# A change to a kernel

A Trainium2 kernel in Tile for eight cores. Each change is traced through the code before it is run; then its result is given, and at the end why.

## The inputs

From the reference program:

~~~python
kernel_name = 'mk_adj_resnorm_d4_adj_r2_6e0825'
~~~

The reference program's inputs, by name, type and shape, before any split over the cores:

~~~text
x: bfloat16 [8, 1024, 64]
adj: bfloat16 [1024, 1024]
L0_gnn_H: bfloat16 [1024, 64]
L0_gnn_W: bfloat16 [64, 64]
L0_gnn_W_ind: bfloat16 [64, 64]
L0_gnn_a_node: bfloat16 [64]
L0_gnn_a_gn: bfloat16 [64]
L0_gnn_a_ge: bfloat16 [64]
L0_gnn_fcW: bfloat16 [64, 128]
L0_gnn_fcb: bfloat16 [128]
L0_gnn_av: bfloat16 [128]
L1_gnn_Wh: bfloat16 [8, 64, 128]
L1_gnn_bh: bfloat16 [8, 128]
L1_gnn_W_out: bfloat16 [1024, 64]
L1_gnn_b_out: bfloat16 [64]
L2_gnn_intervention_value: bfloat16 [1, 64]
L2_gnn_W1: bfloat16 [64, 128]
L2_gnn_b1: bfloat16 [64]
L2_gnn_W2: bfloat16 [64, 64]
L2_gnn_b2: bfloat16 [64]
L3_gnn_W: bfloat16 [64, 64]
L3_gnn_a: bfloat16 [128]
~~~

## The kernel

This version passes the check below. Parts that the changes do not touch are left out, as marked.

~~~python
import numpy as np
import ml_dtypes
import concourse.bass as bass
import concourse.tile as tile
from concourse import mybir
F32 = mybir.dt.float32
BF = mybir.dt.bfloat16
ACT = mybir.ActivationFunctionType
ALU = mybir.AluOpType
AX = mybir.AxisListType
_N_CORES = 8
_GROUPS = [list(range(8))]
_SLOTS = 12
_NEG = -1.0e30
def input_shard_spec():
    return {"x": (("core_a", "core_b", "hbm"), None, None)}
def _windows():
    w = (1.0 + np.arange(1024)) ** -0.5
    w = w / w.mean()
    p = np.clip(0.00390625 * w[:, None] * w[None, :], 0.0, 1.0)
    np.fill_diagonal(p, 1.0)
    pg = np.stack([1.0 - np.prod(1.0 - p[g * 64:(g + 1) * 64], axis=0) for g in range(16)])
# ... lines 23 to 37 left out
_NB, _NBG, _LO, _WID, _TOP, _OFF, _SLT = _windows()
_WMAX = max(128, max(max(w) for w in _WID[:4]))
_OKN = 651
_ALL = 127.5
def _constants():
    idx = np.arange(128)
    tri = np.tile(np.triu(np.ones((64, 64), np.float32)), (2, 1))
    tris = np.triu(np.ones((128, 128), np.float32), 1)
    triu = np.triu(np.ones((128, 128), np.float32))
    cneg = np.zeros((128, 128), np.float32)
    for par in range(2):
        cneg[par * 64:par * 64 + 63, par * 64 + 63] = -1.0
    iota = np.tile(np.arange(256, dtype=np.float32), (128, 1))
# ... lines 51 to 60 left out
def kernel(tc, ins, outs):
    _emit(tc, ins, outs, None)
def _emit(tc, ins, outs, dbg):
    nc = tc.nc
    V, S, G, T = nc.vector, nc.scalar, nc.gpsimd, nc.tensor
    def mm(out, lhsT, rhs, start=True, stop=True):
        return T.matmul(out, lhsT, rhs, start=start, stop=stop, skip_group_check=True)
    from contextlib import ExitStack
    with ExitStack() as ctx:
# ... lines 70 to 73 left out
        def pa(name):
            return pp.tile([128, 1024], F32, name=name, tag="A", bufs=2)
        def pb(shape, name, dt=F32):
            return pp.tile(shape, dt, name=name, tag="B", bufs=3)
        def pc_(shape, name, dt=F32):
            return pp.tile(shape, dt, name=name, tag="C", bufs=1)
        home = {}
        def sb(shape, name, dt=BF, tag=None, pool=wp):
            tag = tag or name
            return home.setdefault(tag, pool).tile(shape, dt, name=name, tag=tag)
        def cb(shape, name, dt=BF, tag=None):
            return sb(shape, name, dt, tag, cp)
# ... lines 86 to 89 left out
        def cc(k, p0=0, p1=128):
            a, b = coff[k]
            return cst[p0:p1, a:b]
        def load(shape, name, src, eng=None, dt=BF):
            t_ = cb(shape, name, dt)
            (eng or nc.sync).dma_start(out=t_[:], in_=src)
            return t_
# ... lines 97 to 100 left out
        nc.sync.dma_start(out=eye[:], in_=eye_d[:, :])
        I128 = eye[:]
        I64 = eye[0:64, 0:64]
        xn = load([128, 8, 64], "xn", ins["x"][0, :, :].rearrange("(t p) f -> p t f", p=128))
# ... lines 105 to 122 left out
        lod = nc.inline_tensor(np.tile(np.concatenate([np.array(_LO, np.float32).T.reshape(-1),
# ... lines 124 to 129 left out
        nc.gpsimd.dma_start(out=fcW[64:128, :], in_=ins["L0_gnn_fcW"][:, :])
        adjT = cb([128, 8, 1024], "adjT")
        QQ = cb([128, 8, 2, 8, 64], "QQ")
        for mt in range(8):
            nc.sync.dma_start_transpose(out=adjT[:, mt, :], in_=ins["adj"][:, mt * 128:(mt + 1) * 128])
        rep_d = nc.inline_tensor(np.tile(np.eye(64), (1, 8)).astype(ml_dtypes.bfloat16), name="krep")
        for hf in range(2):
# ... lines 137 to 150 left out
        a3 = load([64, 2], "a3", ins["L3_gnn_a"][:].rearrange("(o p) -> p o", p=64), nc.gpsimd)
        ones = cb([128, 128], "ones")
        G.memset(ones[:], 1.0)
        okt = cb([128, _OKN], "okt")
        okn = [0]
        def okay(src, op, val, eng=None):
            sh = list(src.shape)
            n = int(np.prod(sh[1:]))
            o = okt[0:sh[0], okn[0]:okn[0] + n]
            if len(sh) == 3:
                o = o.rearrange("p (a b) -> p a b", a=sh[1])
            elif len(sh) == 4:
                o = o.rearrange("p (a b c) -> p a b c", a=sh[1], b=sh[2])
            (eng or G).tensor_scalar(o, src, val, None, op)
            okn[0] += n
# ... lines 166 to 173 left out
        def layernorm(pre, outs_, parts=2, ordered=False):
            n = 8 // parts
            for i in range(parts):
                c = slice(i * n, i * n + n)
                st = rp.tile([128, n, 6], F32, name="ln_st", tag="ln_st")
                ag = rp.tile([128, n, 2], F32, name="ln_ag", tag="ln_ag")
# ... lines 180 to 183 left out
                lnv = rp.tile([128, n], F32, name="ln_ln", tag="ln_ln")
                with tc.issue_after(rstd_i.ins) if ordered and i else ExitStack():
                    S.activation(lnv[:], ag[:, :, 1], ACT.Ln, bias=eps[:])
                rstd = rp.tile([128, n], F32, name="ln_rstd", tag="ln_rstd")
                rstd_i = S.activation(rstd[:], lnv[:], ACT.Exp, scale=-0.5)
                cent = rp.tile([128, n, 64], F32, name="ln_cent", tag="ln_cent")
# ... lines 190 to 193 left out
        for t in range(8):
            T.transpose(ps[:, t * 128:(t + 1) * 128], xn[:, t, :], I128)
        xT = cb([64, 1024], "xT")
        S.activation(xT[:], ps[:], ACT.Copy)
        maskN = cb([128, 8, 2, 64], "maskN")
        V.tensor_scalar(maskN[:, :, 0, :], Hn[:], 0.0, None, ALU.is_gt)
        V.tensor_copy(maskN[:, :, 1, :], maskN[:, :, 0, :])
        ps = pb([128, 512], "ps_mT", BF)
        for t in range(8):
            T.transpose(ps[(t // 4) * 64:(t // 4) * 64 + 64, (t % 4) * 128:(t % 4) * 128 + 128], maskN[:, t, 0, :], I128)
        maskP = cb([128, 512], "maskP")
        V.tensor_copy(maskP[:], ps[:])
        ps = pb([64, 64], "ps_wt", BF)
        T.transpose(ps[:], Wx[:, 0:64], I64)
        WT = cb([64, 64], "WT")
# ... lines 209 to 213 left out
        bg.__enter__()
        pct = pc_([128, 8, 16], "ps_cnt")
        for t in range(8):
            for mt in range(8):
                mm(pct[:, mt, t * 2:t * 2 + 2], adjN[:, t, mt * 128:(mt + 1) * 128], cc("half"))
        mem = sb([128, 8, 16], "mem")
        V.tensor_scalar(mem[:], pct[:], 1.0, None, ALU.min)
        prk_ = pc_([128, 8, 16], "ps_rank")
        for mt in range(8):
            mm(prk_[:, mt, :], cc("triu"), mem[:, mt, :], start=mt == 0, stop=False)
        for mt in range(7):
            mm(prk_[:, mt + 1:8, :], ones[:], mem[:, mt:mt + 1, :].to_broadcast([128, 7 - mt, 16]), start=False)
        key = sb([128, 8, 16], "rkey", F32)
        V.tensor_tensor(key[:], prk_[:], mem[:], ALU.mult)
# ... lines 228 to 232 left out
        LN = cb([128, 2, _SLT], "LN")
# ... lines 234 to 242 left out
        def selectors(t):
            W = max(_WID[t])
# ... lines 245 to 255 left out
            for mt in range(8):
                W = _WID[t][mt]
# ... lines 258 to 278 left out
        hN = cb([128, 8, 65], "hN")
        S.activation(hN[:].rearrange("p (a t) f -> p a t f", a=2)[:, :, :, 0:64], phv[:, :, :, 0:64], ACT.Copy)
        hw = sb([128, 8, 65], "hw")
        V.tensor_tensor(hw[:, :, 0:64].rearrange("p (a t) f -> p a t f", a=2), phv[:, :, :, 0:64],
# ... lines 283 to 300 left out
        yN = cb([128, 8, 65], "yN")
        S.activation(yN[:, :, 0:64], psy[:], ACT.Copy)
        G.memset(yN[:, :, 64:65], 1.0)
        keyP = cb([128, 512], "keyP")
# ... lines 305 to 308 left out
        ps = pb([64, 128], "ps_heT", BF)
        T.transpose(ps[:], heN[:], I128)
        gej = sb([128, 64], "gej", F32)
        V.tensor_tensor(gej[:], aggn[:, 1, :], age[:], ALU.mult)
        heT = sb([64, 128], "heT")
        S.activation(heT[:], ps[:], ACT.Copy)
        gef = sb([128, 1], "gef", F32)
        V.reduce_sum(gef[:], gej[:], axis=AX.X)
# ... lines 317 to 366 left out
        for t in range(4):
            pe_gate = T.transpose(ps[:, t * 128:(t + 1) * 128], OHe[:, t, :, :].rearrange("p a e -> p (a e)"), I128)
        S.activation(OHs[:, 3, :], ps[:], ACT.Copy)
        OHp = cb([128, 128, 8], "OHp")
        bg = tc.high_priority(-300)
# ... lines 372 to 374 left out
        g2.__enter__()
        ps = pc_([128, 8, 64], "ps_whT", BF)
        for h in range(8):
            T.transpose(ps[:, h, :], Wh[:, h, :], I64)
        WhT = cb([128, 8, 64], "WhT")
        S.activation(WhT[:], ps[:], ACT.Copy)
        psb = pc_([128, 8], "ps_bh", BF)
        T.transpose(psb[:], bh[:], eye[0:8, 0:8])
        W0 = sb([128, 8, 2, 64], "W0", BF, "G1")
# ... lines 384 to 387 left out
        V.tensor_copy(Wb[:, :, :, 63], psb[:, :, None].to_broadcast([128, 8, 2]))
        ps = pc_([128, 8, 64], "ps_A")
        for h in range(8):
            mm(ps[:, h, :], W0[:, h, :, :].rearrange("p a f -> p (a f)"), W0[:, h, 0, :])
        A2 = cb([128, 8, 64], "A2")
        S.activation(A2[:], ps[:], ACT.Copy)
        Wp2 = cb([128, 8, 128], "Wp2")
        ps = pc_([128, 8, 128], "ps_wp", BF)
        for h in range(8):
            T.transpose(ps[:, h, :], Wb[:, h, :, :].rearrange("p a f -> p (a f)"), I128)
        S.activation(Wp2[:], ps[:], ACT.Copy)
        ps = pc_([128, 8, 64], "ps_B2")
        for h in range(8):
            mm(ps[:, h, :], Wb[:, h, :, :].rearrange("p a f -> p (a f)"), Wo[:, h, :])
        B2 = cb([128, 8, 64], "B2")
        S.activation(B2[:], ps[:], ACT.Copy, scale=0.01)
        def gather(out, t, lhs, bk, swap=False):
            started = set()
            for mt in range(8):
                W = _WID[t][mt]
                for hf in range(2):
                    lo = _LO[2 * t + hf][mt]
                    x0, x1_ = max(lo, bk * 512), min(lo + W, bk * 512 + 512)
                    if x0 < x1_:
                        o = (64 - hf * 64) if swap else hf * 64
                        mm(out[o:o + 64, x0 - bk * 512:x1_ - bk * 512], lhs(mt, hf),
                           Sel[t][mt][hf][:, x0 - lo:x1_ - lo], start=hf not in started, stop=False)
                        started.add(hf)
        def neg(t):
            for bk in range((_NB[t] + 3) // 4):
                pn = pc_([128, 512], "ps_N")
                gather(pn, t, lambda mt, hf: adjT[:, mt, t * 128 + hf * 64:t * 128 + hf * 64 + 64], bk, True)
                for hf in range(2):
                    r = slice(64 - hf * 64, 128 - hf * 64)
                    n = min(_TOP[2 * t + hf] - bk * 512, 512)
                    o = _OFF[t] + bk * 512
                    if n > 0:
                        S.activation(LN[r, hf, o:o + n], pn[r, 0:n], ACT.Identity, scale=-_NEG, bias=negc[r, :])
# ... lines 426 to 433 left out
        for hf in range(2):
            r = slice(hf * 64, hf * 64 + 64)
            mm(plv[:, hf, :, 0:3], I128, hN[:, hf * 4:hf * 4 + 4, 64:65].to_broadcast([128, 4, 3]), stop=False)
            for t in range(4):
                mm(plv[:, hf, t, 3:4], OHn[:, :, hf * 4 + t], hN[:, hf * 4 + t, 64:65], start=False, stop=False)
# ... lines 439 to 447 left out
        U = cb([128, 8, 65, 4], "U")
# ... lines 449 to 452 left out
        for t2 in range(4):
            pD = pa("ps_D")
            pDv = pD[:].rearrange("p (a b k f) -> p a b k f", a=2, b=2, k=4)
            for a in range(2):
                t = t2 * 2 + a
                r = slice((t // 4) * 64, (t // 4) * 64 + 64)
                mm(pDv[:, a, 0, 0:3, :], I128, hN[:, t:t + 1, 0:64].to_broadcast([128, 3, 64]), stop=False)
                mm(pDv[:, a, 0, 3, :], OHn[:, :, t], hN[:, t, 0:64], start=False, stop=False)
                for k in range(4):
# ... lines 462 to 464 left out
            DA = rp.tile([128, 2, 2, 64, 4], BF, name="DA", tag="P", bufs=3)
            after = tc.issue_after(E_i[t2 - 2].ins) if t2 >= 2 else ExitStack()
            with after:
                S.activation(DA[:].rearrange("p a b f k -> p (a b) k f"), pDv.rearrange("p a b k f -> p (a b) k f"),
                             ACT.Copy)
            z = rp.tile([128, 2, 64, 4], BF, name="z", tag="z")
            V.tensor_tensor(z[:], DA[:, :, 0], beta[:, tq, None, :].to_broadcast([128, 2, 64, 4]), ALU.mult)
            V.tensor_tensor(z[:], z[:], DA[:, :, 1], ALU.add)
            E = rp.tile([128, 2, 64, 4], BF, name="E", tag="E")
# ... lines 474 to 481 left out
        for hf in range(2):
            for k in range(3):
                mm(pgv[:, hf], I128, U[:, hf * 4:hf * 4 + 4, :, k], start=k == 0, stop=False)
            for t in range(4):
                mm(pgv[:, hf, t, :], OHp[:, :, hf * 4 + t], U[:, hf * 4 + t, :, 3], start=False)
# ... lines 487 to 489 left out
        for t in range(8):
            o = pin[:, (t // 4) * 512 + (t % 4) * 65:(t // 4) * 512 + (t % 4) * 65 + 65]
            for mt in range(8):
                mm(o, adjT[:, mt, t * 128:(t + 1) * 128], yN[:, mt, :], start=mt == 0, stop=mt == 7)
        pinv = pin[:].rearrange("p (a b) -> p a b", a=2)[:, :, 0:260].rearrange("p a (t f) -> p a t f", t=4)
        deg = sb([128, 8], "deg", F32)
# ... lines 496 to 503 left out
        def pair_attention(pair, tables):
# ... lines 505 to 507 left out
            for a in range(2):
                c = slice(a * 512, a * 512 + 512)
                for t in range(a * 4, a * 4 + 4):
                    T.transpose(ps[:, t * 128:(t + 1) * 128], pair[:, t, :, :].rearrange("p a f -> p (a f)"), I128)
                V.tensor_copy(pairT[:, c], ps[:, c])
                pk = pa("ps_att")
# ... lines 514 to 554 left out
        def turn(a):
            for t in range(a * 4, a * 4 + 4):
                for hf in range(2):
                    r = slice(hf * 64, hf * 64 + 64)
                    g = T.transpose(ps[r, t, :], xa[r, t, :], eye[r, hf * 64:hf * 64 + 64])
            V.tensor_copy(xaX[:, a * 4:a * 4 + 4, :], ps[:, a * 4:a * 4 + 4, :])
            return g
        def query(t):
            pq = pb([128, 8, 64], "ps_q")
            for h in range(8):
                for hf in range(2):
                    r = slice(hf * 64, hf * 64 + 64)
                    mm(pq[r, h, :], A2[r, h, :], xaX[r, t, :], start=h == 0, stop=False)
            prod = rp.tile([128, 8, 64], BF, name="prod", tag="prod")
            V.tensor_tensor(prod[:], pq[:], xaX[:, t:t + 1, :].to_broadcast([128, 8, 64]), ALU.mult)
            g = mm(pq[:].rearrange("p h j -> p (h j)"), cc("cneg"), prod[:].rearrange("p h j -> p (h j)"), start=False)
            S.activation(QQ[0:64, t, 0, :, :], pq[0:64, :, :], ACT.Copy)
            V.tensor_copy(QQ[64:128, t, 1, :, :], pq[64:128, :, :])
            return g
        Vs = cb([128, _SLT // 128, 2, 64], "Vs")
        def keys(t):
            keys_x(t)
            keys_v(t)
        def keys_x(t):
            for bk in range((_NB[t] + 3) // 4):
                px = pc_([128, 512], "ps_x")
                gather(px, t, lambda mt, hf: xa[:, mt, :], bk)
                for hf in range(2):
                    r = slice(hf * 64, hf * 64 + 64)
                    n = min(_TOP[2 * t + hf] - bk * 512, 512)
                    o = _OFF[t] + bk * 512
                    if n > 0:
                        V.tensor_copy(LN[r, hf, o:o + n], px[r, 0:n])
        def keys_v(t):
            lst = [(b, hf) for b in range(_NB[t]) for hf in range(2) if b < _NBG[2 * t + hf]]
            for c in range(0, len(lst), 8):
                part = lst[c:c + 8]
                pv = pb([128, 8, 64], "ps_V")
                for i, (b, hf) in enumerate(part):
                    mm(pv[:, i, :], LN[:, hf, _OFF[t] + b * 128:_OFF[t] + (b + 1) * 128], eye[:, hf * 64:hf * 64 + 64])
                o = (_OFF[t] // 128) * 2 + c
                g = V.tensor_copy(Vs[:].rearrange("p b a f -> p (b a) f")[:, o:o + len(part), :], pv[:, 0:len(part), :])
            return g
# ... lines 598 to 614 left out
        def scores(t, u):
            pS = pa("ps_S")
            for i, (hf, b) in enumerate(u):
                q = slice(_OFF[t] + b * 128, _OFF[t] + (b + 1) * 128)
                mm(pS[:, i * 512:(i + 1) * 512], LN[:, hf, q], QQ[:, t, hf, :, :].rearrange("p h j -> p (h j)"))
            P = rp.tile([128, 1024], BF, name="P", tag="P", bufs=3)
            n = len(u) * 512
            S.activation(P[:, 0:n], pS[:, 0:n], ACT.Exp)
            return P
        def values(t, u, last, P):
            first = t not in pU
            if first:
                pU[t] = pb([128, 4, 2, 64], "ps_U")
            for i, (hf, b) in enumerate(u):
                for hp in range(4):
                    mm(pU[t][:, hp, hf, :], P[:, i * 512 + hp * 128:i * 512 + hp * 128 + 128],
                       Vs[:, _OFF[t] // 128 + b, hf, :], start=first and i == 0 and hp == 0, stop=False)
        def hidden(t):
            pu = pU.pop(t)
            V.reciprocal(rhA[:, t], pu[:, :, :, 63])
            un = rp.tile([128, 4, 2, 64], BF, name="un", tag="z")
            V.tensor_tensor(un[:], pu[:], rhA[:, t, :, :, None].to_broadcast([128, 4, 2, 64]), ALU.mult)
            pt = pb([128, 512], "ps_uT", BF)
            for hp in range(4):
                T.transpose(pt[:, hp * 128:hp * 128 + 128], un[:, hp, :, :].rearrange("p a f -> p (a f)"), I128)
            ut = rp.tile([128, 8, 64], BF, name="ut", tag="E")
            V.tensor_copy(ut[:].rearrange("p h j -> p (h j)"), pt[:])
            return t, ut
        def hidden2(t, ut):
# ... lines 644 to 649 left out
            R = rp.tile([128, 8, 2, 64], BF, name="R", tag="R", bufs=2)
# ... lines 651 to 662 left out
        HK = cb([66, 1024], "HK", BF, "OHn")
        HQ = cb([66, 1024], "HQ", BF, "OHp")
        G.memset(V2[:, :, 64:65], 1.0)
        G.memset(HK[64:66, :], 1.0)
        def out_prologue(t0, t1):
# ... lines 668 to 673 left out
            hx = rp.tile([128, n, 66], BF, name="hx", tag="prod")
            S.activation(hx[:, :, 0:64], hb[:, t0:t1, :], ACT.Copy)
            V.tensor_scalar(hx[:, :, 64], c2, -1.0, None, ALU.mult)
            V.scalar_tensor_tensor(hx[:, :, 65], c2, -1.0, hx[:, :, 64], ALU.mult, ALU.subtract)
            ps = pb([66, n * 128], "ps_hT", BF)
            for t in range(n):
                T.transpose(ps[:, t * 128:(t + 1) * 128], hx[:, t, :], I128)
            V.tensor_copy(HK[0:64, cols], ps[0:64, :])
            S.activation(HQ[:, cols], ps[:], ACT.Copy)
            V.tensor_tensor(V2[:, t0:t1, 0:64], hb[:, t0:t1, :], bo[:, None, :].to_broadcast([128, n, 64]), ALU.add)
        def out_scores(nh, m2):
            pS = pa("ps_S2")
            cols = slice(nh * 512, nh * 512 + 512)
            for i in range(2):
                mt = 2 * m2 + i
                mm(pS[:, i * 512:i * 512 + 512], HK[:, mt * 128:(mt + 1) * 128], HQ[:, cols], stop=False)
                mm(pS[:, i * 512:i * 512 + 512], I128, negT[:, mt, cols], start=False)
            P = rp.tile([128, 2, 512], BF, name="P", tag="P", bufs=3)
            S.activation(P[:].rearrange("p a b -> p (a b)"), pS[:], ACT.Exp)
            return nh, m2, P
        pO = {}
        def out_values(nh, m2, P):
            if nh not in pO:
                pO[nh] = pb([128, 4, 65], "ps_O")
            for i in range(2):
                mt = 2 * m2 + i
                for t in range(4):
                    mm(pO[nh][:, t, :], P[:, i, t * 128:(t + 1) * 128], V2[:, mt, :],
                       start=m2 == 0 and i == 0 and t == 0, stop=mt == 7)
        def keep_warm(n):
            pw = pc_([128, 512], "ps_warm")
            for _ in range(n):
                mm(pw[:], I128, adjT[:, 0, 0:512])
        ro = sb([128, 8], "ro", F32)
        oo = sb([128, 8, 64], "oo", F32, "fb")
        pre1 = sb([128, 8, 64], "pre1", F32, "pre")
        def out_finish(a):
            c = slice(a * 4, a * 4 + 4)
            V.reciprocal(ro[:, c], pO[a][:, :, 64])
            V.tensor_tensor(oo[:, c, :], pO[a][:, :, 0:64], ro[:, c, None].to_broadcast([128, 4, 64]), ALU.mult)
            V.scalar_tensor_tensor(oo[:, c, :], oo[:, c, :], 0.01, oo[:, c, :], ALU.mult, ALU.max)
            V.tensor_tensor(pre1[:, c, :], oo[:, c, :], x1[:, c, :], ALU.add)
# ... lines 716 to 718 left out
        hid = None
        def finish_hidden():
            hidden2(*hid)
            for at, a, b in ((4, 0, 4), (6, 4, 7), (7, 7, 8)):
                if hid[0] == at:
                    out_prologue(a, b)
        for i, (t, u, last) in enumerate(units):
            P = scores(t, u)
            if last and nk < 8:
                keys(nk)
                query(nk)
                if nk in (4, 5):
                    neg(nk + 2)
                nk += 1
            if pend is not None:
                values(*pend)
                if hid is not None:
                    finish_hidden()
                    hid = None
                if pend[2]:
                    hid = hidden(pend[0])
            pend = (t, u, last, P)
            if i == 0:
                keys(1)
                query(1)
                neg(3)
        with tc.high_priority(-50), tc.issue_after(v0_gate.ins):
            for mt in range(8):
                V.tensor_scalar(negT[:, mt, :], adjT[:, mt, :], 1.0, 1e15, ALU.subtract, ALU.mult)
        Db = []
        with tc.issue_after(xa_gate.ins):
            for n, tag in ((3, "sel0"), (2, "sel1"), (2, "sel2"), (1, "sel4")):
                d = cb([128, n, 1024], "bin" + tag, BF, tag)
                for i in range(n):
                    m = len(Db)
                    G.tensor_tensor(d[:, i, :], negT[:, m, :], adjT[:, m, :], ALU.mult)
                    Db.append(d[:, i, :])
        early = [out_scores(0, 0), out_scores(0, 1)]
        values(*pend)
        if hid is not None:
            finish_hidden()
        hid = hidden(7)
        finish_hidden()
        with tc.issue_after(xa_gate.ins), tc.issue_after(xx_gate.ins):
            W1d = cb([64, 2, 2, 64], "W1d")
            V.tensor_copy(W1d[:], W1[:].rearrange("p (k f) -> p k f", k=2)[:, :, None, :].to_broadcast([64, 2, 2, 64]))
            V.tensor_copy(W2[:, 1, :], W2[:, 0, :])
            ps = pc_([128, 3, 64], "ps_l2T", BF)
            T.transpose(ps[:, 0, :], W1d[:, 0, :, :].rearrange("p a f -> p (a f)"), I64)
            T.transpose(ps[:, 1, :], W1d[:, 1, :, :].rearrange("p a f -> p (a f)"), I64)
            T.transpose(ps[:, 2, :], W2[:].rearrange("p a f -> p (a f)"), I64)
            L2T = cb([128, 3, 64], "L2T")
            V.tensor_copy(L2T[:], ps[:])
            b2r = cb([64, 128], "b2r")
            V.tensor_copy(b2r[:], b2[:].to_broadcast([64, 128]))
            ps = pc_([128, 4, 64], "ps_l2M")
            mm(ps[:, 0, :], W2[:].rearrange("p a f -> p (a f)"), L2T[0:64, 0, :])
            mm(ps[:, 1, :], W2[:].rearrange("p a f -> p (a f)"), L2T[0:64, 1, :])
            mm(ps[:, 2, :], b2r[:], L2T[0:64, 1, :])
            mm(ps[0:64, 3, 0:1], L2T[0:64, 0, :], b2[:])
            mm(ps[64:128, 3, 0:1], L2T[0:64, 0, :], b2[:])
            L2M = cb([128, 2, 64], "L2M")
            V.tensor_copy(L2M[:], ps[:, 0:2, :])
            uc = cb([128, 64], "uc", F32)
            V.tensor_copy(uc[:], ps[:, 2, :])
            b1f = cb([128, 1], "b1f", F32)
            V.tensor_copy(b1f[:], b1[:])
            b1e = cb([128, 1], "b1e", F32)
            V.tensor_tensor(b1e[:], ps[:, 3, 0:1], b1f[:], ALU.add)
            a3r = cb([64, 128], "a3r")
            V.tensor_copy(a3r[:], a3[:, 0:1].to_broadcast([64, 128]))
            ps3 = pc_([64, 64], "ps_w3T", BF)
            T.transpose(ps3[:], W3[:], I64)
            ps = pc_([64, 129], "ps_w3")
            mm(ps[:, 0:128], W3[:], a3r[:])
            mm(ps[:, 128:129], W3[:], a3[:, 1:2])
            W3T = cb([64, 66], "W3T")
            V.tensor_copy(W3T[:, 0:64], ps3[:])
            V.tensor_copy(W3T[:, 64:65], ps[:, 128:129])
            V.tensor_copy(W3T[:, 65:66], ps[:, 0:1])
            wa3 = cb([64, 128], "wa3")
            V.tensor_copy(wa3[:], ps[:, 0:128])
        with tc.high_priority(-200), tc.issue_after(xa_gate.ins):
            kw = sb([128, 8, 16], "kw", F32, "pd_")
            G.tensor_tensor(kw[:], key[:], lot[:, 128:256].rearrange("p (a g) -> p a g", g=16), ALU.subtract)
            okay(kw[:], ALU.is_le, 0.0)
            km = sb([128, 8, 16], "km", F32, "ps_")
            G.tensor_tensor(km[:], key[:], mem[:], ALU.mult)
            G.tensor_tensor(km[:], km[:], mem[:], ALU.subtract)
            okay(km[:], ALU.is_ge, 0.0)
            okay(we[:], ALU.is_lt, 1e25)
            okay(rden[:], ALU.is_lt, 1e25)
            okay(rden[:], ALU.is_gt, 1e-25)
            okay(wb, ALU.is_lt, 1e25)
            okay(rdn[:], ALU.is_lt, 1e25)
            okay(rdn[:], ALU.is_gt, 1e-25)
            okay(top[:], ALU.is_le, 128.0)
        seq = [(0, 2), (0, 3), (1, 0), (1, 1), (1, 2), (1, 3)]
        for nh, m2 in seq:
            cur = out_scores(nh, m2)
            out_values(*early.pop(0))
            early.append(cur)
            if (nh, m2) == (1, 1):
                out_finish(0)
        for e in early:
            out_values(*e)
        out_finish(1)
        pbin = pc_([128, 512], "ps_bin")
        def fill(n):
            for _ in range(n):
                mm(pbin[:, 192:512], I128, adjT[:, 0, 0:320], start=False, stop=False)
        def binary(i0, i1):
            for i in range(i0, i1):
                dd = Db[i // 8][:, (i % 8) * 128:(i % 8 + 1) * 128]
                mm(pbin[:, 0:128], dd, dd, start=i == 0, stop=i == 63)
        binary(0, 24)
        for t in range(8):
            for h2 in range(4):
                for hf in range(2):
                    o = 128 + t * 8 + h2 * 2 + hf
                    mm(pbin[:, o:o + 1], QQ[:, t, hf, 2 * h2:2 * h2 + 2, :].rearrange("p h j -> p (h j)"),
                       eye[:, hf * 64 + 63:hf * 64 + 64], start=False, stop=False)
        pre = pre1
        x2 = cb([128, 8, 64], "x2", F32)
        xb2 = cb([128, 8, 64], "xb2")
        layernorm(pre[:], [(V, xb2[:]), (G, x2[:])])
        if dbg is not None and "x2" in dbg:
            nc.sync.dma_start(out=dbg["x2"][:, :].rearrange("(t p) f -> p t f", p=128), in_=x2[:])
        x2c_i, v_i = [None], [None]
        def layer2(x2, xb2):
            ps = pb([128, 1024], "ps_x2T", BF)
            vT = cb([128, 1024], "vT", BF, "xT")
            x2c = cb([128, 8, 64], "x2c", F32)
            x2c_i[0] = G.tensor_tensor(x2c[:], x2[:], b2B[:, None, :].to_broadcast([128, 8, 64]), ALU.add)
            hT = [None, None]
            for step in range(3):
                ph = [pb([128, 256], "ps_h2") for _ in range(2)]
                u = rp.tile([128, 2, 2, 2, 64], BF, name="u", tag="z")
                def gathered(tiles, c, first=False, last=False):
                    for i, mt in enumerate(tiles):
                        for hf in range(2):
                            st = first if isinstance(first, bool) else first[hf]
                            mm(ph[c][hf * 64:hf * 64 + 64, :], u[:, (mt % 4) // 2, mt // 4, mt % 2, :],
                               adjT[:, mt, hf * 512 + c * 256:hf * 512 + c * 256 + 256],
                               start=st and i == 0, stop=last and i == len(tiles) - 1)
                def rectified(c):
                    hT[c] = rp.tile([128, 256], BF, name="hT", tag="E")
                    S.activation(hT[c][:], ph[c][:], ACT.Relu, bias=(b1f if step == 0 else b1e)[:])
                if step == 0:
                    pua = pa("ps_u")
                    pu = [pua[:, k * 512:k * 512 + 256].rearrange("p (t f) -> p t f", t=4) for k in range(2)]
                    for a in range(2):
                        cols = slice(a * 512, a * 512 + 512)
                        own = slice(a * 64, a * 64 + 64)
                        for t in range(a * 4, a * 4 + 4):
                            for k in range(1 + a):
                                T.transpose(ps[k * 64:k * 64 + 64, t * 128:(t + 1) * 128], xb2[:, t, :], I128)
                        fill((0, 0)[a])
                        rows = slice(0, 64 + 64 * a)
                        V.tensor_copy(vT[rows, cols], ps[rows, cols])
                        if a == 0:
                            V.tensor_copy(vT[0:64, 0:1], iv[:])
                        for t in range(a * 4, a * 4 + 4):
                            mm(pu[a][:, t % 4, :], vT[0:64, t * 128:(t + 1) * 128], L2T[0:64, 1, :])
                        fill((0, 0)[a])
                        V.tensor_copy(u[:, :, a].rearrange("p q t f -> p q (t f)"),
                                      pu[a].rearrange("p (q t) f -> p q (t f)", q=2))
                        for c in range(2):
                            mm(ph[c][own, :], L2T[own, 0, :], vT[own, a * 512 + c * 256:a * 512 + c * 256 + 256],
                               start=a == 0, stop=False)
                        for c in range(2):
                            gathered(range(a * 4, a * 4 + 4), c, (False, a == 0), a == 1)
                            if a == 1:
                                rectified(c)
                else:
                    hs = list(hT)
                    for q in range(2):
                        pua = pa("ps_u")
                        for t in range(2):
                            for k in range(2):
                                r = slice(k * 64, k * 64 + 64)
                                mm(pua[:, k * 512 + t * 64:k * 512 + t * 64 + 64], hs[q][r, t * 128:t * 128 + 128],
                                   L2M[r, 1, :])
                        V.tensor_tensor(u[:, q], pua[:].rearrange("p (k c) -> p k c", k=2)[:, :, 0:128].rearrange(
                            "p k (t f) -> p k t f", t=2), uc[:, None, None, :].to_broadcast([128, 2, 2, 64]), ALU.add)
                        for k in range(2):
                            r = slice(k * 64, k * 64 + 64)
                            mm(ph[q][r, :], L2M[r, 0, :], hs[q][r, :], start=q == 0, stop=False)
                        for c in range(2):
                            gathered([q * 2, q * 2 + 4, q * 2 + 1, q * 2 + 5], c, q == 0 and c == 1, q == 1)
                            if q == 1:
                                rectified(c)
            pvs = [pb([128, 4, 64], "ps_v") for _ in range(2)]
            for q in range(2):
                for t in range(2):
                    for k in range(2):
                        r = slice(k * 64, k * 64 + 64)
                        v_i[0] = mm(pvs[k][:, q * 2 + t, :], hT[q][r, t * 128:t * 128 + 128], L2T[r, 2, :])
            pre = sb([128, 8, 64], "pre2", F32, "pre")
            for a in range(2):
                V.tensor_tensor(pre[:, a * 4:a * 4 + 4, :], pvs[a][:], x2c[:, a * 4:a * 4 + 4, :], ALU.add)
            return pre
        pre = layer2(x2, xb2)
        with tc.issue_after(v_i[0].ins):
            binary(24, 64)
        bin_ = sb([128, 128], "bin_", F32, "pd_")
        with tc.high_priority(-100):
            V.tensor_tensor(bin_[:], pbin[:, 0:128], I128, ALU.mult)
            okay(bin_[:], ALU.is_le, 0.0)
        xb3 = cb([128, 8, 64], "xb3", BF, "maskP")
        layernorm(pre[:], [(V, xb3[:])])
        if dbg is not None and "x3" in dbg:
            d3 = sb([128, 8, 64], "d3", F32, "fc")
            V.tensor_copy(d3[:], xb3[:])
            nc.sync.dma_start(out=dbg["x3"][:, :].rearrange("(t p) f -> p t f", p=128), in_=d3[:])
        ps = pb([64, 1024], "ps_x3T", BF)
        x3T = cb([64, 1024], "x3T", BF, "maskN")
        pe1 = pa("ps_e1")
        R3 = sb([128, 1024], "R3")
        pwh = pa("ps_wh")
        pwv = pwh[:].rearrange("p (a b) -> p a b", a=2)[:, :, 0:264].rearrange("p a (t f) -> p a t f", t=4)
        for a in range(2):
            c = slice(a * 512, a * 512 + 512)
            for t in range(a * 4, a * 4 + 4):
                T.transpose(ps[:, t * 128:(t + 1) * 128], xb3[:, t, :], I128)
            fill((0, 0)[a])
            V.tensor_copy(x3T[:, c], ps[:, c])
            for t in range(a * 4, a * 4 + 4):
                mm(pwv[:, a, t % 4, :], x3T[:, t * 128:(t + 1) * 128], W3T[:])
            mm(pe1[:, c], wa3[:], x3T[:, c])
            fill((0, 0)[a])
        E2 = sb([128, 8], "E2", F32)
        S.activation(E2[:].rearrange("p (a t) -> p a t", a=2), pwv[:, :, :, 64], ACT.Exp)
        for a in range(2):
            c = slice(a * 512, a * 512 + 512)
            S.activation(R3[:, c], pe1[:, c], ACT.Exp, scale=0.8)
        F2 = sb([128, 8], "F2", F32)
        S.activation(F2[:].rearrange("p (a t) -> p a t", a=2), pwv[:, :, :, 64], ACT.Exp, scale=0.2)
        nF2 = sb([128, 8], "nF2", F32)
        V.tensor_scalar(nF2[:], F2[:], -1.0, None, ALU.mult)
        e12 = sb([128, 2, 4, 2], "e12", F32)
        S.activation(e12[:], pwv[:, :, :, 64:66], ACT.Square)
        okay(e12[:], ALU.is_lt, 900.0)
        with tc.high_priority(-400):
            okay(rhA[:].rearrange("p t a b -> p t (a b)"), ALU.is_lt, 1e31)
            okay(rhA[:].rearrange("p t a b -> p t (a b)"), ALU.is_gt, 1e-30)
            okay(c2A[:], ALU.is_gt, 30.0)
            okay(ro[:], ALU.is_lt, 1e20)
            okay(ro[:], ALU.is_gt, 1e-30)
            ccs = sb([128, 64], "ccs", F32, "gej")
            S.activation(ccs[:], pbin[:, 128:192], ACT.Copy)
            okay(ccs[:], ALU.is_lt, -30.0)
        Wh3 = sb([128, 8, 65], "Wh3")
        G.memset(Wh3[:, :, 64:65], 1.0)
        V.tensor_copy(Wh3[:, :, 0:64].rearrange("p (a t) f -> p a t f", a=2), pwv[:, :, :, 0:64])
        FW = sb([128, 8, 65], "FW", BF, "keyN")
        G.tensor_tensor(FW[:], Wh3[:], F2[:, :, None].to_broadcast([128, 8, 65]), ALU.mult)
        px = pb([128, 8, 64], "ps_x3r", BF)
        x3v = x3T[:].rearrange("f (p t) -> f t p", t=8)
        for t in range(8):
            T.transpose(px[:, t, :], x3v[:, t, :], I64)
        x3r = sb([128, 8, 64], "x3r", F32, "fd")
        with tc.high_priority(-60):
            S.activation(x3r[:], px[:], ACT.Copy)
        pO = [pb([128, 4, 65], "ps_O3") for _ in range(2)]
        split = {1: G, 3: G, 5: V, 7: V}
        order = [0, 2, 4, 1, 5, 6, 3, 7]
        Ps = {}
        for mt in (1, 3, 5, 7):
            Ps[mt] = sb([128, 1024], f"P3_{mt}", BF, {1: "pairT", 3: "R2", 5: "G1", 7: "G2"}[mt])
            S.activation(Ps[mt][:], R3[:], ACT.Relu, scale=E2[:, mt:mt + 1], bias=nF2[:, mt:mt + 1])
            if split[mt] is G:
                G.tensor_tensor(Ps[mt][:], Ps[mt][:], adjT[:, mt, :], ALU.mult)
        first = True
        for mt in (1, 3, 5, 7):
            av_ = adjT[:, mt, :].rearrange("m (p t) -> m t p", t=8)
            for t in range(8):
                mm(pO[t // 4][:, t % 4, :], av_[:, t, :], FW[:, mt, :], start=first and t % 4 == 0, stop=False)
            first = False
        for i, mt in enumerate(order):
            if mt not in split:
                Ps[mt] = rp.tile([128, 1024], BF, name="P3", tag="P", bufs=3)
                V.tensor_scalar(Ps[mt][:], R3[:], E2[:, mt:mt + 1], F2[:, mt:mt + 1], ALU.mult, ALU.max)
            if split.get(mt) is not G:
                V.tensor_tensor(Ps[mt][:], Ps[mt][:], adjT[:, mt, :], ALU.mult)
            P3v = Ps[mt][:].rearrange("m (p t) -> m t p", t=8)
            for t in range(8):
                mm(pO[t // 4][:, t % 4, :], P3v[:, t, :], Wh3[:, mt, :], start=False, stop=i == 7)
        assert okn[0] == _OKN, okn
        oks = sb([128, 1], "oks", F32)
        S.activation(okt[:], okt[:], ACT.Copy, accum_out=oks[:])
        okl = sb([128, 9], "okl")
        G.tensor_scalar(okl[:, 8:9], oks[:], _OKN - 0.5, None, ALU.is_gt)
        r3 = sb([128, 8], "r3", F32)
        o3 = sb([128, 8, 64], "o3", F32, "fa")
        for a in range(2):
            V.reciprocal(r3[:, a * 4:a * 4 + 4], pO[a][:, :, 64])
        V.tensor_scalar(okl[:, 0:8], r3[:], 1e20, None, ALU.is_lt)
        if dbg is not None and "ok" in dbg:
            nc.sync.dma_start(out=dbg["ok"][:, :], in_=okt[:])
        okm = sb([128, 1], "okm")
        V.tensor_reduce(okm[:], okl[:], axis=AX.X, op=ALU.min)
        pok = pc_([128, 1], "ps_ok")
        mm(pok[:], ones[:], okm[:])
        bad = sb([128, 1], "bad", mybir.dt.int32)
        V.tensor_scalar(bad[:], pok[:], _ALL, None, ALU.is_lt)
        pre3 = sb([128, 8, 64], "pre3", F32, "Vs")
        e3 = sb([128, 8, 64], "e3", F32, "fb")
        q3 = sb([128, 8, 64], "q3", F32, "fc")
        for a in range(2):
            c = slice(a * 4, a * 4 + 4)
            V.tensor_tensor(o3[:, c, :], pO[a][:, :, 0:64], r3[:, c, None].to_broadcast([128, 4, 64]), ALU.mult)
            S.activation(e3[:, c, :], o3[:, c, :], ACT.Exp)
            V.scalar_tensor_tensor(q3[:, c, :], o3[:, c, :], 0.0, x3r[:, c, :], ALU.max, ALU.add)
            V.scalar_tensor_tensor(pre3[:, c, :], e3[:, c, :], 1.0, q3[:, c, :], ALU.min, ALU.add)
        def slow():
            def gat_rows(KT, hN_, D, nt, An):
                pS = pa("ps_gs")
                for c in range(2):
                    mm(pS[:, c * 512:c * 512 + 512], KT[:, nt * 128:nt * 128 + 128], KT[:, c * 512:c * 512 + 512])
                sc = sb([128, 1024], "gs_s", F32, "sel0")
                V.tensor_tensor(sc[:], pS[:], An[:, nt, :], ALU.mult)
                zz = sb([128, 1024], "gs_z", BF, "sel2")
                V.tensor_scalar(zz[:], sc[:], 0.0, -1e16, ALU.is_equal, ALU.mult)
                V.tensor_tensor(sc[:], sc[:], zz[:], ALU.add)
                return attend(sc, [hN_[:, mt, 0:D] for mt in range(8)], D)
            def attend(sc, vals, D):
                mx = sb([128, 1], "gs_m", F32)
                V.reduce_max(mx[:], sc[:], axis=AX.X)
                V.tensor_scalar(mx[:], mx[:], -1.0, None, ALU.mult)
                den = sb([128, 1], "gs_d", F32)
                Pf = rp.tile([128, 1024], BF, name="Pf", tag="P", bufs=3)
                S.activation(Pf[:], sc[:], ACT.Exp, bias=mx[:], accum_out=den[:])
                pt = pb([128, 1024], "ps_gT", BF)
                for mt in range(8):
                    T.transpose(pt[:, mt * 128:mt * 128 + 128], Pf[:, mt * 128:mt * 128 + 128], I128)
                PT = rp.tile([128, 1024], BF, name="PT", tag="P", bufs=3)
                V.tensor_copy(PT[:], pt[:])
                pn = pb([128, 128], "ps_gn")
                for mt in range(8):
                    mm(pn[:, 0:D], PT[:, mt * 128:mt * 128 + 128], vals[mt], start=mt == 0, stop=mt == 7)
                rd = sb([128, 1], "gs_r", F32)
                V.reciprocal(rd[:], den[:])
                return pn, rd
            def turned(tiles, name, tag, n=64):
                pt = pb([n, 1024], "ps_tu", BF)
                for t in range(8):
                    T.transpose(pt[:, t * 128:t * 128 + 128], tiles[t], I128)
                o = cb([n, 1024], name, BF, tag)
                V.tensor_copy(o[:], pt[:])
                return o
            def elu(dst, src, tmp):
                V.tensor_scalar(tmp, src, 0.0, None, ALU.min)
                S.activation(tmp, tmp, ACT.Exp)
                V.tensor_scalar(dst, src, 0.0, None, ALU.max)
                V.scalar_tensor_tensor(dst, tmp, -1.0, dst, ALU.add, ALU.add)
            def masked(dst, sc, mk, neg_, tmp):
                V.tensor_scalar(tmp, mk, 1.0, neg_, ALU.subtract, ALU.mult)
                V.tensor_tensor(dst, sc, mk, ALU.mult)
                V.tensor_tensor(dst, dst, tmp, ALU.add)
            def rows_of(view):
                An = cb([128, 8, 1024], "An", BF, "adjN")
                for t in range(8):
                    pt = pb([128, 1024], "ps_An", BF)
                    for mt in range(8):
                        T.transpose(pt[:, mt * 128:mt * 128 + 128], view(t, mt), I128)
                    V.tensor_copy(An[:, t, :], pt[:])
                return An
            An = rows_of(lambda t, mt: adjT[:, mt, t * 128:t * 128 + 128])
            xTs = turned([xn[:, t, :] for t in range(8)], "xTs", "xT")
            mk = sb([128, 8, 64], "s_mk", BF, "keyP")
            V.tensor_scalar(mk[:], Hn[:], 0.0, None, ALU.is_gt)
            mkT = turned([mk[:, t, :] for t in range(8)], "s_mkT", "G1")
            wn = sb([64, 64], "s_wn", BF, "heN")
            V.tensor_copy(wn[:], Wx[:, 64:65].to_broadcast([64, 64]))
            pS = pa("ps_ss")
            for c in range(2):
                mm(pS[0:64, c * 512:c * 512 + 512], wn[:], xTs[:, c * 512:c * 512 + 512])
            sl = sb([64, 1024], "s_sl", F32, "sel0")
            V.tensor_scalar(sl[:], pS[0:64, :], 0.2, None, ALU.mult)
            V.tensor_tensor(sl[:], sl[:], pS[0:64, :], ALU.max)
            tm = sb([64, 1024], "s_tm", F32, "LN")
            masked(sl[:], sl[:], mkT[:], 1e9, tm[:])
            mx = sb([128, 1], "gs_m", F32)
            V.reduce_max(mx[0:64], sl[:], axis=AX.X)
            V.tensor_scalar(mx[0:64], mx[0:64], -1.0, None, ALU.mult)
            den = sb([128, 1], "gs_d", F32)
            S.activation(tm[:], sl[:], ACT.Exp, bias=mx[0:64], accum_out=den[0:64])
            rd = sb([128, 1], "gs_r", F32)
            V.reciprocal(rd[0:64], den[0:64])
            al = sb([64, 1024], "s_al", BF, "G2")
            V.tensor_scalar(al[:], tm[:], rd[0:64], None, ALU.mult)
            pt = pb([128, 8, 64], "ps_al", BF)
            for t in range(8):
                T.transpose(pt[:, t, :], al[:, t * 128:t * 128 + 128], I64)
            alT = rp.tile([128, 8, 64], BF, name="s_alT", tag="z")
            V.tensor_copy(alT[:], pt[:])
            hs = cb([128, 8, 66], "s_h", BF, "hN")
            pS = pa("ps_sh")
            for t in range(8):
                o = pS[:, (t // 4) * 512 + (t % 4) * 66:(t // 4) * 512 + (t % 4) * 66 + 66]
                mm(o, xTs[:, t * 128:t * 128 + 128], Wx[:])
                V.tensor_copy(hs[:, t, :], o)
            hg = sb([128, 8], "s_hg", F32)
            V.tensor_scalar(hg[:].rearrange("p (a t) -> p a t", a=2),
                            pS[:].rearrange("p (a c) -> p a c", a=2)[:, :, 0:264].rearrange(
                                "p a (t f) -> p a t f", t=4)[:, :, :, 65], 0.5, None, ALU.mult)
            pg_ = pb([64, 64], "ps_sa")
            for t in range(8):
                mm(pg_[:], alT[:, t, :], hs[:, t, 0:64], start=t == 0, stop=t == 7)
            ag = sb([64, 64], "s_ag")
            V.tensor_copy(ag[:], pg_[:])
            agf = sb([64, 64], "s_agf", F32, "gej")
            V.tensor_copy(agf[:], pg_[:])
            tmp64 = sb([64, 64], "s_t64", F32, "s_t64")
            hef = sb([64, 64], "s_hef", F32, "ex")
# ... lines 1135 to 1140 left out
            T.transpose(pt[:, 1, 0:64], heb[:, 1, :], I64)
            T.transpose(pt[:, 2, :], age[:], I128)
            hT3 = sb([64, 3, 128], "s_hT3", BF, "pd_")
            V.tensor_copy(hT3[:, 0:2, 0:64], pt[:, 0:2, 0:64])
# ... lines 1145 to 1199 left out
            prs = rp.tile([128, 8, 2, 64], BF, name="s_pair", tag="E")
            for t in range(8):
                pi = pb([128, 65], "ps_si")
                for mt in range(8):
                    mm(pi[:], adjT[:, mt, t * 128:t * 128 + 128], ys[:, mt, :], start=mt == 0, stop=mt == 7)
                rd = sb([128, 1], "gs_r", F32)
                V.tensor_scalar(rd[:], pi[:, 64:65], 1.0, None, ALU.max)
# ... lines 1207 to 1216 left out
            with tc.For_i(0, 8, 1) as h:
# ... lines 1218 to 1237 left out
                for nt in range(8):
# ... lines 1239 to 1243 left out
                    pt = pb([128, 128], "ps_sc", BF)
                    T.transpose(pt[:], cab[:], I128)
                    caT = sb([128, 128], "s_caT", BF, "heT")
                    V.tensor_copy(caT[:], pt[:])
# ... lines 1248 to 1266 left out
            xT3 = turned([xb3s[:, t, :] for t in range(8)], "s_xT3", "xT")
            An3 = rows_of(lambda t, mt: adjT[:, mt, :].rearrange("m (p t) -> m t p", t=8)[:, t, :])
            wa2 = sb([64, 128], "s_wa2", BF, "t1")
            V.tensor_copy(wa2[:], W3T[:, 64:65].to_broadcast([64, 128]))
            w3s = rp.tile([128, 8, 64], BF, name="s_w3", tag="z")
# ... lines 1272 to 1301 left out
            V.tensor_tensor(pre3[:], oS[:], x3s[:], ALU.add)
        redo = nc.values_load(bad[0:1, 0:1], min_val=0, max_val=1)
        xo = cb([128, 512], "xo")
        with tc.If(redo > 0, preferred_fallthrough_block=False) as arm:
# ... lines 1306 to 1324 left out
~~~

## The check

Each version is built for the chip and then run in the instruction-level simulator with its race detector on. The run must end, and the outputs must be finite and agree with the reference within bounds. A version can fail by a data race, a semaphore race, a deadlock, NaN or inf, wrong values, a read of memory that it has not written, or a refusal by the build. The simulator fills memory that was never written with NaN and refuses most reads of bytes that still belong to an earlier tile. Tile gives a tile its slot at its first write; tiles of one tag take their slots in the order in which the code first writes them, while other ready work may be reordered; a deadlock over slots is found when the kernel is built. The race detector takes semaphore waits and drains, with what follows from them, as order. Queue order serves between TensorE's matmuls and transposes, except in the row-tile case below; on another engine it does not order a compute instruction's write after an earlier compute instruction's read, whatever the distance. It also counts as data races, when nothing orders them, two engines on one PSUM bank and 32-partition quadrant, reads included; two matmuls from different row tiles of one tiling mode into one bank and quadrant; and two Pool instructions in which different Q7 cores both read or both write the same 16 partitions, the cores being counted from each operand's start partition. A wait on an engine's compute instruction covers its earlier compute instructions. Most reads of SBUF or PSUM bytes last written under another tensor's name are refused, padding included.

## Change 1, to the kernel above

~~~diff
--- before.py
+++ after.py
@@ -826,7 +826,7 @@
         pbin = pc_([128, 512], "ps_bin")
         def fill(n):
             for _ in range(n):
-                mm(pbin[:, 192:512], I128, adjT[:, 0, 0:320], start=False, stop=False)
+                mm(pbin[:, 192:508], I128, adjT[:, 0, 0:316], start=False, stop=False)
         def binary(i0, i1):
             for i in range(i0, i1):
                 dd = Db[i // 8][:, (i % 8) * 128:(i % 8 + 1) * 128]
@@ -873,14 +873,14 @@
                         for t in range(a * 4, a * 4 + 4):
                             for k in range(1 + a):
                                 T.transpose(ps[k * 64:k * 64 + 64, t * 128:(t + 1) * 128], xb2[:, t, :], I128)
-                        fill((0, 0)[a])
+                        fill((2, 2)[a])
                         rows = slice(0, 64 + 64 * a)
                         V.tensor_copy(vT[rows, cols], ps[rows, cols])
                         if a == 0:
                             V.tensor_copy(vT[0:64, 0:1], iv[:])
                         for t in range(a * 4, a * 4 + 4):
                             mm(pu[a][:, t % 4, :], vT[0:64, t * 128:(t + 1) * 128], L2T[0:64, 1, :])
-                        fill((0, 0)[a])
+                        fill((1, 2)[a])
                         V.tensor_copy(u[:, :, a].rearrange("p q t f -> p q (t f)"),
                                       pu[a].rearrange("p (q t) f -> p q (t f)", q=2))
                         for c in range(2):
@@ -1005,6 +1005,8 @@
             for t in range(8):
                 mm(pO[t // 4][:, t % 4, :], P3v[:, t, :], Wh3[:, mt, :], start=False, stop=i == 7)
         assert okn[0] == _OKN, okn
+        spare = sb([128, 1], "spare")
+        S.activation(spare[:], pbin[:, 192:193], ACT.Copy)
         oks = sb([128, 1], "oks", F32)
         S.activation(okt[:], okt[:], ACT.Copy, accum_out=oks[:])
         okl = sb([128, 9], "okl")
@@ -1018,10 +1020,10 @@
             nc.sync.dma_start(out=dbg["ok"][:, :], in_=okt[:])
         okm = sb([128, 1], "okm")
         V.tensor_reduce(okm[:], okl[:], axis=AX.X, op=ALU.min)
-        pok = pc_([128, 1], "ps_ok")
-        mm(pok[:], ones[:], okm[:])
+        pok = pbin[:, 511:512]
+        mm(pok, ones[:], okm[:])
         bad = sb([128, 1], "bad", mybir.dt.int32)
-        V.tensor_scalar(bad[:], pok[:], _ALL, None, ALU.is_lt)
+        V.tensor_scalar(bad[:], pok, _ALL, None, ALU.is_lt)
         pre3 = sb([128, 8, 64], "pre3", F32, "Vs")
         e3 = sb([128, 8, 64], "e3", F32, "fb")
         q3 = sb([128, 8, 64], "q3", F32, "fc")
~~~

### Trace

1. The diff, hunk by hunk.
 - `fill`: the output narrows from `pbin[:, 192:512]` to `pbin[:, 192:508]`, and the moving operand from `adjT[:, 0, 0:320]` to `0:316`.
 - `layer2`, first call: `fill((0, 0)[a])` becomes `fill((2, 2)[a])`. This adds TensorE work in the single bank of `ps_bin` (tag C, bufs=1).
 - `layer2`, second call: it becomes `fill((1, 2)[a])`.
 - After the `okn` assert: a new SBUF tile `spare` [128,1] BF, and a ScalarE Copy from `pbin[:, 192:193]`.
 - `pok`: the separate C tile `ps_ok` goes; `pok` is now the view `pbin[:, 511:512]`, written by one matmul and read by VectorE into `bad`.

2. Shapes of `fill`. Columns 192 to 507 are 316 columns, and `0:316` of `adjT[:, 0]` is 316. `I128` is [128,128], so the output has 128 partitions. `pbin` is [128,512] F32, 2048 bytes, one bank, and 316 columns are below 512. Operands are BF in SBUF and the output is fp32 in PSUM, as TensorE needs. The shapes hold.

3. How many fills run? `layer2` calls them only under `if step == 0`. For a=0 there are 2 then 1; for a=1 there are 2 then 2. Total 7 per call of `layer2`. Steps 1 and 2 have none, and both calls in the layer 3 loop are still `fill((0, 0)[a])`. So column 192 is written seven times before the `spare` read in program order.

4. What do the fills accumulate on? All use `start=False`. `binary(0, 24)` comes earlier and its i=0 matmul has `start=i == 0`. The Trainium skill's PSUM page says that such a matmul clears the bits of the whole 2 KiB bank over the quadrants written, here all four. The `QQ` matmuls then write only 128:192 and `binary` only 0:128.
 So the first fill meets clear bits in 192:508 and overwrites; fills 2 to 7 add. Column 192 ends as 7 times a finite `adjT` value. No NaN follows.

5. Do the fills disturb the useful columns? `binary` at i=24 continues on 0:128 with `start=False` after the fills. A fill sets bits only for columns 192 to 507, and clears none. Bits of 0:128 stay set from i=0 to 23, so i=24 to 63 keep adding. Columns 128 to 191, the `QQ` sums that `ccs` reads, are not named by any fill. The sums are untouched.

6. Could a fill be taken by the scheduler ahead of the i=0 start? The fills need only `adjT` and `I128`, while `binary` needs `Db` from GpSimd. All name one bank of one tile, and dependencies are kept at bank level, TensorE pairs by queue order.
 The fills' values reach only `spare`, which nothing reads. The `start` of i=0 clears bits, not data, and its own columns are written by itself. The useful columns do not rest on the fills' values.

7. Row tiles. The fill contracts over 128 rows, as do `dd` by `dd`, the `QQ` matmuls and `ones` by `okm`. Neighbours in `layer2` with 64-row operands, such as `L2T[own, 0, :]`, write `ph` (tag B) and `pua` (tag A), which are other banks. No two row tiles meet in the `pbin` bank.

8. The `spare` instruction. ScalarE reads one fp32 PSUM column and writes BF SBUF, a legal pair. The tag `spare` is new among the printed names, and its slot is first written by this Copy, so no earlier reader has to be waited for. Growth is one [128,1] BF tile with its padding; the SBUF total cannot be formed because pool lines are left out. Nothing reads `spare`, so no uninitialised value leaves it.

9. Does the `spare` read collide with another engine on the bank? The candidates include the TensorE `binary(24, 64)`, the VectorE read `pbin[:, 0:128]` into `bin_`, and the later `pok` matmul. Tile's bank tracking serialises any two engines on one bank within a tensor, reads included, and the existing pair `bin_` on VectorE and `ccs` on ScalarE already needs that same order. The new read is a third member, not a new kind. Sharing an engine with `ccs` adds no cross-engine pair there.

10. The `pok` write. `mm(pok, ones[:], okm[:])` keeps the default `start=True`. It clears the bits of the whole bank and overwrites column 511. Does that spoil a sum still needed? By data flow: `okm` needs `okl`, whose column 8 needs `oks`, which sums `okt` on ScalarE. `okt` receives `okay(bin_[:], ...)` and `okay(ccs[:], ...)`, so both useful reads of `pbin` are complete, even with priorities of -100 and -400. Data is not cleared in any case. The remaining reader, `spare`, is earlier in the code on the same bank, so the matmul is ordered behind it.

11. Value in column 511. Fills stop at 507, which is what the narrowing to 508 buys. The matmul gives the sum over 128 partitions of `okm`, 128 when every test holds, against `_ALL` of 127.5. `V.tensor_scalar(bad[:], pok, ...)` reads exactly that column after the matmul. It is an AP already, so dropping `[:]` is right. `bad` is still int32 and the fast path is chosen as before. Columns 508 to 510 are neither written by the new code nor read.

12. Slots of tag C. `ps_bin` now lives at least until the read into `bad`. Would another C tile be wanted in between, with bufs=1? The code from `ps_bin` to `bad` allocates `ps_x2T`, `ps_h2`, `ps_v`, `ps_x3T`, `ps_x3r`, `ps_O3` (tag B) and `ps_u`, `ps_e1`, `ps_wh` (tag A); `ps_ok` was the only other C tile, and it is gone. `layernorm` has some lines left out, but its printed tiles are from `rp`. A later C tile would wait for the release of `ps_bin`, and none is asked for. No cycle forms.

13. The removed tile also removed a slot handover, that is, the wait of `ps_ok` on the release of `ps_bin`. Its work, holding the `pok` matmul behind `bin_` and `ccs`, is done by the chain of step 10 and by tracking on the same tile. `okn` is not altered: `spare` adds no `okay`, so the assert against 651 stands.

14. Weighing. No printed line yields a certain fault. The riskiest new access is the `start=True` matmul into column 511 of a bank holding live sums; the chain `bin_`/`ccs` to `okt` to `oks` to `okl` to `okm` closes it. Next is the ScalarE read of column 192, closed by the seven fills. Small doubts remain over the unseen SBUF margin. The forecast is that the run ends with the same outputs as before.

Verdict before the run: it passes the check (chance of passing: 88 in 100).

### Result

The version passed the check.

## Why change 1 passed

A near version deadlocked:

~~~text
concourse.bass_interp.DeadlockException: Deadlock detected!
Tile ps_ok_3078 (needed by I-3079, InstMatmult from kernel.py::67) is waiting for a slot of tag 'C' of pool 'psum' (bufs=1); all of that tag's slots are held by ps_bin_2477.
If the tiles on a line above must be live at the same time, raise bufs= for their tag or give some of them another tag.
Core 0, ins I-3081, InstTensorScalarPtr from kernel.py::1024 deadlocked waiting for instruction I-3079, InstMatmult from kernel.py::67 to complete in instruction I-3081
Core 0, ins I-3094, InstTensorLoad from kernel.py::1303 deadlocked waiting for instruction I-3081, InstTensorScalarPtr from kernel.py::1024 to complete in instruction I-3094
[cut]
~~~

From that version to this one:

~~~diff
--- before.py
+++ after.py
@@ -827,5 +827,5 @@
         def fill(n):
             for _ in range(n):
-                mm(pbin[:, 192:512], I128, adjT[:, 0, 0:320], start=False, stop=False)
+                mm(pbin[:, 192:508], I128, adjT[:, 0, 0:316], start=False, stop=False)
         def binary(i0, i1):
             for i in range(i0, i1):
@@ -1006,4 +1006,6 @@
                 mm(pO[t // 4][:, t % 4, :], P3v[:, t, :], Wh3[:, mt, :], start=False, stop=i == 7)
         assert okn[0] == _OKN, okn
+        spare = sb([128, 1], "spare")
+        S.activation(spare[:], pbin[:, 192:193], ACT.Copy)
         oks = sb([128, 1], "oks", F32)
         S.activation(okt[:], okt[:], ACT.Copy, accum_out=oks[:])
@@ -1019,8 +1021,8 @@
         okm = sb([128, 1], "okm")
         V.tensor_reduce(okm[:], okl[:], axis=AX.X, op=ALU.min)
-        pok = pc_([128, 1], "ps_ok")
-        mm(pok[:], ones[:], okm[:])
+        pok = pbin[:, 511:512]
+        mm(pok, ones[:], okm[:])
         bad = sb([128, 1], "bad", mybir.dt.int32)
-        V.tensor_scalar(bad[:], pok[:], _ALL, None, ALU.is_lt)
+        V.tensor_scalar(bad[:], pok, _ALL, None, ALU.is_lt)
         pre3 = sb([128, 8, 64], "pre3", F32, "Vs")
         e3 = sb([128, 8, 64], "e3", F32, "fb")
~~~

The place most likely to break was tag C of the PSUM pool, with bufs=1. In the near version `pok = pc_([128, 1], "ps_ok")` asked for a second C tile. The message says that `ps_ok_3078`, needed by I-3079, waited for the slot held by `ps_bin_2477`. I-3081, the read into `bad`, waited on I-3079, and the load I-3094 on I-3081.

Here `pok = pbin[:, 511:512]` asks for no slot, and no printed line after `ps_bin` asks for another C tile, so that wait cannot arise. The handover rule is in the code and the message: one slot, and a new C tile needs the old one released.

Why `ps_bin` was never released is not named. Every useful read of it precedes `okm` by data. With `fill((0, 0)[a])` the same handover to `ps_ok` passed. The near version already had the nonzero fills, so likely those writes kept the tile held. `spare` now reads column 192. Whether it alone would release the tile is not run.

The narrowed fill leaves column 511 to the flag, and the chain `bin_`/`ccs`, `okt`, `oks`, `okl`, `okm` puts that matmul after the useful reads.

On a chip. No chip run of this version is shown, and a pass in the simulator leaves that open.

The trace in hindsight. Step 12 decided it: `ps_ok` was the only later C tile printed, and it is gone. The recounts hold: 2+1+2+2 = 7 fills per call of `layer2`, 316 columns from 192 to 507, and 128 against 127.5.

The gap lies in steps 12 and 13. They treat the removed handover as only a lost wait and do not ask whether the fills would have left `ps_ok` without a slot, which is what the near version met. `spare` is traced as a harmless read.

Steps 8 and 12 leaned partly on left-out lines, the pools and `layernorm`; the pass settles the SBUF margin and the slot doubt for this build. Step 10's ordering rests on printed data flow.

To carry over. When filler matmuls are added to a PSUM tile whose tag has bufs=1, check where the filler is called and whether a later tile of that tag needs the slot; putting the later result in a free column of the same tile removes that wait.
